# A change to a kernel

A Trainium2 kernel in raw Bass. Each change is traced through the code before it is run; then its result is given, and at the end why.

## The inputs

The reference program's inputs, by name, type and shape:

~~~text
x: float32 [4, 256, 128]
cond_1024: float32 [4, 128]
L0_cond_W_mod: float32 [128, 768]
L0_cond_b_mod: float32 [768]
L0_cond_W_qkv: float32 [128, 3072]
L0_cond_W_out: float32 [1024, 128]
L0_cond_b_out: float32 [128]
L0_cond_W1: float32 [128, 512]
L0_cond_b1: float32 [512]
L0_cond_W2: float32 [512, 128]
L0_cond_b2: float32 [128]
L1_cond_w_norm1: float32 [128]
L1_cond_t1_w1: float32 [128, 128]
L1_cond_t1_b1: float32 [128]
L1_cond_t1_w2: float32 [128, 256]
L1_cond_t1_b2: float32 [256]
L1_cond_w_norm2: float32 [128]
L1_cond_t2_w1: float32 [128, 128]
L1_cond_t2_b1: float32 [128]
L1_cond_t2_w2: float32 [128, 256]
L1_cond_t2_b2: float32 [256]
L1_cond_wq: float32 [128, 128]
L1_cond_bq: float32 [128]
L1_cond_wk: float32 [128, 128]
L1_cond_bk: float32 [128]
L1_cond_wv: float32 [128, 128]
L1_cond_bv: float32 [128]
L1_cond_wo: float32 [128, 128]
L1_cond_bo: float32 [128]
L1_cond_w_gate: float32 [128, 512]
L1_cond_w_up: float32 [128, 512]
L1_cond_w_down: float32 [512, 128]
L2_cond_wi: float32 [128, 128]
L2_cond_ni: float32 [128]
L2_cond_wf: float32 [128, 128]
L2_cond_nf: float32 [128]
L2_cond_wg: float32 [128, 128]
L2_cond_ng: float32 [128]
L2_cond_wo: float32 [128, 128]
L2_cond_no_: float32 [128]
L2_cond_gn: float32 [128]
L2_cond_wm1: float32 [1024, 128]
L2_cond_nm1: float32 [128]
L2_cond_wm2: float32 [128, 512]
L2_cond_nm2: float32 [512]
L2_cond_wa0: float32 [128, 128]
L2_cond_na0: float32 [128]
L2_cond_wa1: float32 [1152, 128]
L2_cond_na1: float32 [128]
L2_cond_wa2: float32 [128, 576]
L2_cond_na2: float32 [576]
L2_cond_wa3: float32 [768, 128]
L2_cond_ba3: float32 [768]
L2_cond_na3: float32 [128]
L2_cond_wr: float32 [768]
L2_cond_wa4: float32 [768, 768]
L2_cond_ba4: float32 [768]
L2_cond_na4: float32 [768]
L3_cond_norm_g: float32 [128]
L3_cond_norm_b: float32 [128]
L3_cond_Wq: float32 [128, 128]
L3_cond_bq: float32 [128]
L3_cond_Wk: float32 [128, 128]
L3_cond_bk: float32 [128]
L3_cond_Wv: float32 [128, 128]
L3_cond_bv: float32 [128]
L3_cond_emb_W: float32 [128, 256]
L3_cond_emb_b: float32 [256]
L3_cond_sn_g: float32 [128]
L3_cond_sn_b: float32 [128]
L3_cond_out_W: float32 [128, 128]
L3_cond_out_b: float32 [128]
~~~

## The kernel

This version passes the check below. Parts that the changes do not touch are left out, as marked.

~~~python
import concourse.bass as bass
import numpy as np
from concourse import mybir
from contextlib import ExitStack
F32 = mybir.dt.float32
BF16 = mybir.dt.bfloat16
F32R = mybir.dt.float32r
ALU = mybir.AluOpType
ACT = mybir.ActivationFunctionType
AX = mybir.AxisListType.X
P = 128
NB, SEQ = 4, 256
QT = SEQ // P
TT_ = NB * QT
TOK = NB * SEQ
H = 16
DH0, DH1 = 64, 8
INNER = H * DH0
FF = 512
ADA = 576
AC = 96
# ... lines 22 to 29 left out
W0, W0N = columns([("mod", 768), ("qkv", 3 * INNER), ("out", INNER), ("w1", FF), ("w2", FF)])
W1, W1N = columns([("t1w1", P), ("t1w2", 2 * P), ("t2w1", P), ("t2w2", 2 * P), ("qkv", 3 * P), ("wo", P),
                   ("gate", FF), ("up", FF), ("down", FF)])
W2, W2N = columns([("wa0", P), ("wa1", 2 * ADA), ("wa3", OUT6), ("wa4", 6 * OUT6), ("wi", P), ("wf", P),
                   ("wg", P), ("wo", P), ("wm1", 2 * FF), ("wm2", FF)])
W3, W3N = columns([("qkv", 3 * P), ("out", P), ("emb", 2 * P)])
COL, COLN = columns([("c", NB), ("b_mod", 6), ("b1", 4), ("t1b1", 1), ("t1b2", 2), ("t2b1", 1), ("t2b2", 2),
                     ("wn1", 1), ("wn2", 1), ("embb", 2), ("ng", 1), ("nb", 1), ("sng", 1), ("snb", 1), ("bk3", 1)])
ROW, ROWN = columns([("gates", 2 * P), ("b_out", P), ("b2", P), ("bqkv1", 3 * P), ("bo1", P), ("ni", P),
# ... lines 39 to 47 left out
def cond_seq_kernel(nc, x, w0, w1, w2, wa2, w3, col, row, adr, tab, out):
    ctx = ExitStack()
    with ctx:
        sems = {}
        def S(name):
            if name not in sems:
                sems[name] = ctx.enter_context(nc.semaphore(name))
            return sems[name]
        def sb(name, shape, dt=F32):
            return ctx.enter_context(nc.sbuf_tensor(name, shape, dt))
        w0s, w1s, w3s = sb("w0s", [P, W0N]), sb("w1s", [P, W1N]), sb("w3s", [P, W3N])
        w2s = sb("w2s", [P, W2N])
        wa2s = sb("wa2s", [AC, 6 * P])
        cols, rows = sb("cols", [P, COLN]), sb("rows", [P, ROWN])
# ... lines 62 to 66 left out
        ones = sb("ones", [P, P])
        halves = sb("halves", [P, 8])
        def part(t, at, name, a=0, b=None):
            s, e = at[name]
            return t[:, s + a:(e if b is None else s + b)]
        xs = sb("xs", [P, TT_, P])
        xn = sb("xn", [P, TT_, P])
        tab_ = sb("tab_", [P, 2 * TT_, P])
        ta, tb = tab_[:, 0:TT_, :], tab_[:, TT_:2 * TT_, :]
        xT = sb("xT", [P, TOK])
        big = sb("big", [P, 4 * TOK])
        bns = sb("bns", [P, TT_, 6])
        mv = sb("mv", [P, TT_, 2])
        rstd = sb("rstd", [P, TT_])
        gates = sb("gates", [P, NB, 2, P])
# ... lines 82 to 87 left out
        def views(area, *named):
            found, n = [], 0
            for shape in named:
                size = int(np.prod(shape))
                v = area[:, n:n + size]
                if len(shape) > 1:
                    names = "abc"[:len(shape)]
                    v = v.rearrange(f"p ({' '.join(names)}) -> p {' '.join(names)}",
                                    **{k: d for k, d in zip(names, shape)})
# ... lines 97 to 102 stand in the diff
        magic = sb("magic", [P, 2])
        wsum = sb("wsum", [P, len(QUANT)])
        wpart = sb("wpart", [P, 6])
# ... lines 106 to 110 left out
        km = sb("km", [P, NB])
        ks = sb("ks", [P, NB])
        def placed(name, shape, dt=F32):
            return ctx_area.enter_context(nc.sbuf_tensor(name, shape, dt))
        with ExitStack() as ctx_area:
# ... lines 116 to 119 left out
            mrow = placed("mrow", [P, 2, SEQ], F32R)
        vtm = vpad[:, 16:].rearrange("p (t h d) -> p t h d", t=TT_, d=32)
        LAYER1_END = 8 * TOK + 16 + TT_ * H * 32 + 4 * P + 2 * SEQ
# ... lines 123 to 129 stand in the diff
        prob, aT = views(big[:, :], (4, QT * SEQ), (8 * SEQ,))
        more, = views(ta.rearrange("p t d -> p (t d)"), (2, QT * SEQ))
# ... lines 132 to 136 left out
        par, fT, fTm = views(area[:, :], (NB, OUT6), (TOK,), (TT_, P))
# ... lines 138 to 148 left out
        yb = tb[:, 6:6 + QT, :]
# ... lines 150 to 160 left out
        bank = [ctx.enter_context(nc.psum_tensor(f"bank{i}", [P, 512], F32)) for i in range(8)]
        bankb = [b[:, :].bitcast(BF16) for b in bank]
        block = ctx.enter_context(nc.Block())
        def row_bc(r, n):
            return r.unsqueeze(1).to_broadcast([r.shape[0], n, r.shape[1]])
        def two(i):
            return bank[i][:, :].rearrange("p (t d) -> p t d", d=P)
        ADA_NAMES = ["wa0", "wa1", "wa2", "wa3", "wa4"]
# ... lines 169 to 174 left out
        NORMS = ["n0a", "n0b", "n1a", "n1b", "n3", "n3y"]
# ... lines 176 to 180 left out
        def half_of(half):
            return range(4 * half, 4 * half + 4)
        def nth(tags, tag, half):
            return 2 * list(tags).index(tag) + half + 1
# ... lines 185 to 218 left out
        M_LAG, PV_LAG, F_LAG = 10, 18, 34
# ... lines 220 to 280 left out
        def m1_bank(u):
            return u if u < 8 else (u - 6) % 8
# ... lines 283 to 288 stand in the diff
            return parts_of(b, i, 1, F32R)
        @block.sync
        def _(sp):
            sp.dma_start(cols[:, :], col).then_inc(S("col_in"), 16)
            sp.dma_start(xs[:, :, :], x.rearrange("(t p) d -> p t d", p=P)).then_inc(S("x_in"), 16)
            sp.dma_start(part(w0s, W0, "mod"), w0[:, 0:768]).then_inc(S("wmod_in"), 16)
            sp.dma_start(tabs[:, :], tab).then_inc(S("tab_in"), 16)
            for i in range(3):
                lo, hi = 768 + i * INNER, 768 + (i + 1) * INNER
                sp.dma_start(w0s[:, lo:hi], w0[:, lo:hi]).then_inc(S(("wq0_in", "wk0_in", "wv0_in")[i]), 16)
            sp.dma_start(rows[:, :], row[0, :].partition_broadcast(P)).then_inc(S("row_in"), 16)
            sp.dma_start(w0s[:, 768 + 3 * INNER:W0N], w0[:, 768 + 3 * INNER:W0N]).then_inc(S("w0_in"), 16)
            sp.dma_start(w1s[:, :], w1).then_inc(S("w1_in"), 16)
            sp.dma_start(w3s[:, :], w3).then_inc(S("w3_in"), 16)
# ... lines 303 to 311 left out
        def _(pool):
# ... lines 313 to 334 left out
            pool.memset(vpad[:, :], 0.0).then_inc(S("v_zero"), 1)
            pool.memset(mcol[:, :, :, :], 0.0).then_inc(S("m_zero"), 1)
            pool.wait_ge(S("v_zero"), 1)
            pool.memset(vtm[:, :, :, DH1:DH1 + 1], 1.0).then_inc(S("v_zero"), 1)
            def deviation(tag, which=(0, 1)):
                n, (eps, width) = dev_index(tag), DEVIATIONS[tag]
                for half in which:
                    r = dev2[:, n, 4 * half:4 * half + 4]
                    if tag in STATS:
                        pool.wait_ge(S("stats"), nth(STATS, tag, half))
                        pool.tensor_scalar(r, mv[:, 4 * half:4 * half + 4, 1], eps, None, ALU.add
                                           ).then_inc(S("variance"), 1)
                    else:
                        pool.wait_ge(S("squared"), nth(SQUARED, tag, half))
                        pool.tensor_scalar(r, sq[:, n, 4 * half:4 * half + 4], 1.0 / width, eps, ALU.mult,
# ... lines 350 to 355 stand in the diff
                j = QI[name]
                src, dst = part(w2s, W2, name), part(l2q, L2Q, name)
                pool.tensor_scalar(src, src, wscale[:, j:j + 1], MAGIC, ALU.mult, ALU.add).then_inc(S("wq_step"), 1)
                pool.wait_ge(S("wq_step"), steps[0] + 1)
                pool.tensor_scalar(src, src, MAGIC, 1.0, ALU.subtract, ALU.min).then_inc(S("wq_step"), 1)
                pool.wait_ge(S("wq_step"), steps[0] + 2)
                steps[0] += 2
                pool.tensor_scalar(dst, src, -1.0, None, ALU.max).then_inc(S("l2q"), 1)
            BEHIND = {"wa0": ("wi", "wf"), "wa1": ("wg", "wo"), "wa2": ("wm1",), "wa3": ("wm2",)}
            pool.wait_ge(S("x_ready"), 2)
# ... lines 366 to 385 left out
        def _(act):
            def acti(o, i, f, **kw):
                return nc.scalar.activation(o, i, f, **kw)
# ... lines 389 to 468 left out
            for i in range(2):
                acti(hid1[:, i, :], bank[3][:, 4 * i:4 * i + 4], ACT.Silu,
                     bias=part(cols, COL, ("t1b1", "t2b1")[i])).then_inc(S("hid1"), 1)
            for half in range(2):
                modulated("n0b", half, lambda b: mod0[:, 4, b:b + 1], lambda b: mod0[:, 3, b:b + 1])
            for u in range(8):
                act.wait_ge(S("m0_hmm"), u + 1)
                j, half = u % 4, u // 4
                acti(big[:, j * TOK + half * 512:j * TOK + half * 512 + 512], bank[u][:, :], ACT.Gelu,
                     bias=part(cols, COL, "b1", j, j + 1)).then_inc(S("m0_h"), 1)
            act.wait_ge(S("x_ready"), 1)
# ... lines 480 to 487 stand in the diff
                    if b >= 2:
                        act.wait_ge(S("a1_part"), 4 * (b - 2) + 2 * (i + 1))
# ... lines 490 to 500 stand in the diff
            act.wait_ge(S("adr_in"), 16)
            acti(SRC["wa0"], SRC["wa0"], ACT.Silu).then_inc(S("silu_row"), 1)
            def ada_square(name):
                n, width = list(ADA_DEVIATIONS).index(name), ADA_DEVIATIONS[name]
                acti(a4[:, 1, 0:width], SRC[name], ACT.Square, accum_out=a4s[:, 2:3]).then_inc(S("ada_square"), 1)
            def ada_result(name, s):
                act.wait_ge(S("ada_worth"), ADA_NAMES.index(name) + 1)
                lo, hi = splits(ADA_SHAPE[name][2])[s]
                act.wait_ge(S("ada_mm"), ada_pieces(name) + s + 1)
                acti(DST[name][:, lo:hi], ring_bank("AP", ADA_NAMES.index(name), s)[0:NB, 0:hi - lo], ACT.Copy,
                     scale=a4s[:, 5:6]
                     ).then_inc(S("ada_piece"), 1)
            def weave(i):
                if i == WEAVE["wa2"] - 1:
                    act.wait_ge(S("ada_piece"), ada_pieces("wa2"))
                    acti(a4[:, 0, 0:ADA], a4[:, 2, 0:ADA], ACT.Silu).then_inc(S("silu_row"), 1)
# ... lines 517 to 632 left out
            def hidden_squares(t):
# ... lines 634 to 636 left out
                m = acti(junk[:, t % 2, :], big[:, t * FF:(t + 1) * FF], ACT.Square,
                         accum_out=sq[:, dev_index("hh"), t:t + 1])
                m.then_inc(S("m2_square"), 1)
                if t % 4 == 3:
                    act.wait_ge(S("m2_square"), t + 1)
                    act.sem_inc(S("squared"), 1)
            def hidden_turned(t):
                act.wait_ge(S("m2_hqT"), t + 1)
                acti(hqT[:, t % 2, :, :], bankb[t % 2][:, 0:512], ACT.Copy).then_inc(S("m2_hqTs"), 1)
            act.wait_ge(S("squared"), 2 * len(SQUARED) - 2)
            for t in range(2 * TT_):
                if t < TT_:
                    act.wait_ge(S("m2_mm"), t + 1)
                    acti(big[:, t * FF:(t + 1) * FF], bank[2 * (t % 2) + 2][:, :], ACT.Silu,
                         scale=am2[:, t // 4, 0, t % 4:t % 4 + 1]).then_inc(S("m2_silu"), 1)
# ... lines 652 to 654 left out
                if 0 <= r < TT_ and r % 2 == 0:
                    act.wait_ge(S("l2_scale"), 7 + r // 4)
                    acti(hidn[:, r, :], hidn[:, r, :], ACT.Copy, scale=qs[:, r // 4, 1, r % 4:r % 4 + 1]
# ... lines 658 to 687 stand in the diff
        def _(pe):
            mm = nc.tensor.matmul
# ... lines 690 to 697 left out
            for b in range(NB):
                for g in range(2):
                    o = (b % 2) * 2 * P + g * P
                    m = mm(bank[1 + b // 2][:, o:o + P], silu_rep[:, b, :],
# ... lines 702 to 707 stand in the diff
                    m = nc.tensor.transpose(two(6 + half)[:, t % 4, :], xn[:, t, :], ident)
                m.then_inc(S("normed_T"), 1)
            normed_T("n0a", 0)
            normed_T("n0a", 1)
            pe.wait_ge(S("identb"), 1)
            def unit(i):
                b, j = i // UNITS, i % UNITS
                if i < 8:
                    pe.wait_ge(S("xT"), (1, 1, 2, 4)[i % 4])
                else:
                    pe.wait_ge(S("xT"), b + 1)
                if i >= 4:
                    pe.wait_ge(S(unit_taken(i - 4 if i < 8 else i - 1)[0]), unit_taken(i - 4 if i < 8 else i - 1)[1])
                if j == 6 and b >= 2:
                    pe.wait_ge(S("a0_y"), b - 1)
                to, rhs = bank[unit_bank(i)], xT[:, b * SEQ:(b + 1) * SEQ]
# ... lines 724 to 760 left out
            def pair_values(p):
# ... lines 762 to 764 left out
                if p >= 1:
                    pe.wait_ge(S("a0_aT"), p)
# ... lines 767 to 772 left out
                if p == TOTAL_STEP - VALUE_LAG:
                    pe.wait_ge(S("wsum"), 1)
# ... lines 775 to 790 stand in the diff
            for s in range(PAIRS + VALUE_LAG + 1):
                units = step_units(s)
# ... lines 793 to 835 left out
            for u in range(8):
                j, half = u % 4, u // 4
                pe.wait_ge(S("xT"), NB + (4 if u >= 4 else 2))
# ... lines 839 to 842 left out
                m.then_inc(S("m0_hmm"), 1)
                if u == 5:
# ... lines 845 to 872 stand in the diff
                    pe.wait_ge(S(before[0]), before[1])
                return ring_bank(*entry)
            def kept_busy(n, to):
# ... lines 876 to 878 left out
            def ada_turn(name):
                n, r = ADA_SHAPE[name][0:2]
                to = ring_enter("AT", ADA_NAMES.index(name), 0)
                kept_busy(TURN_BUSY[name], to[:, 256:512])
                pe.wait_ge(S("ada_row"), 3 * ADA_NAMES.index(name) + 3)
# ... lines 884 to 887 left out
            def ada_product(name, s):
                n, r, width = ADA_SHAPE[name]
                pe.wait_ge(S("ada_qTs"), ADA_NAMES.index(name) + 1)
                pe.wait_ge(S("wq"), pieces_to(name))
                lo, hi = splits(width)[s]
                to = ring_enter("AP", ADA_NAMES.index(name), s)
# ... lines 894 to 904 left out
            def turn_outputs(half):
                pe.wait_ge(S("a1_norm"), 2 * (half + 1))
                to = bank[6] if half else ring_enter("T", 0, 0)
                for t in half_of(half):
                    m = nc.tensor.transpose(to[:, (t % 4) * P:(t % 4 + 1) * P], att1[:, t, :], ident)
                m.then_inc(S("a1_aTmm"), 1)
            def outputs(half):
# ... lines 912 to 919 stand in the diff
                return slice(h % 4 * 32, h % 4 * 32 + 32), h // 4, n // H * SEQ
            def scores1(n):
                to = [ring_enter("S", x, 0) for x in (n, n + 1)]
# ... lines 923 to 929 left out
            def turn_maxima(c):
                pe.wait_ge(S("a1_hl"), c + 1)
                to = ring_enter("M", c, 0)
# ... lines 933 to 966 left out
            def turn_values(b):
                to = ring_enter("F", b, 0)
                kept_busy(6, to[:, :])
                pe.wait_ge(S("a1_av"), b + 1)
                for q in range(QT):
                    for c in range(2):
# ... lines 973 to 979 stand in the diff
                    scores1(i)
                if i < LEAD:
                    kept_busy(4, bank[4][:, :])
                if i % 8 == M_LAG % 8 and 0 <= i - M_LAG < NH:
                    to = turn_maxima((i - M_LAG) // 8)
# ... lines 985 to 1089 left out
            for t in range(TT_ + 1):
# ... lines 1091 to 1098 left out
                if t >= 1:
                    r = t - 1
                    pe.wait_ge(S("m2_hqTs"), r + 1)
                    for c in range(4):
                        m = mm(two(6 + r // 4)[:, r % 4, :], hqT[:, r % 2, c, :], part(l2q, L2Q, "wm2", c * P, (c + 1) * P),
                               start=(c == 0), stop=(c == 3))
                    m.then_inc(S("m2_ymm"), 1)
# ... lines 1106 to 1128 stand in the diff
                pe.wait_ge(S("l3_ctx"), 2 * half + 2)
                for t in half_of(half):
                    m = mm(two(half)[:, t % 4, :], xT[:, t * P:(t + 1) * P], ctx3[:, t // QT, :], start=True, stop=True)
                m.then_inc(S("l3_y"), 1)
            contexts(0)
            contexts(1)
            for half in range(2):
# ... lines 1136 to 1146 stand in the diff
        @block.vector
        def _(dve):
            V = nc.vector
            chain = [0]
            def link(ins):
                chain[0] = chain[0] + 1
                ins.then_inc(S("dve_step"), 1)
                dve.wait_ge(S("dve_step"), chain[0])
            def tt(o, a, b, op=ALU.mult):
                return V.tensor_tensor(o, a, b, op)
            def ts(o, a, s1, s2, op0, op1=ALU.bypass):
                return V.tensor_scalar(o, a, s1, s2, op0, op1) if s2 is not None else V.tensor_scalar(o, a, s1, None, op0)
            def by_tile(v):
                return v.unsqueeze(2).to_broadcast([P, v.shape[1], P])
            def mark(ins):
                chain[0] += 1
                ins.then_inc(S("dve_step"), 1)
                return chain[0]
            def after(step):
                dve.wait_ge(S("dve_step"), step)
            def dev(tag, t):
# ... lines 1168 to 1185 stand in the diff
                for t in half_of(half):
                    m = ts(xn[:, t, :], xs[:, t, :], dev(tag, t), None, ALU.mult)
                m.then_inc(S("normed"), 1)
            def batched(t):
                return t.rearrange("p (b q) d -> p b q d", q=QT)
            def par_of(t, j):
                return par[:, t // QT, j * P:(j + 1) * P]
            def centred(tag, half, j):
                dve.wait_ge(S("stats"), nth(STATS, tag, half))
# ... lines 1195 to 1271 left out
                V.tensor_reduce(nmax[:, c % 2, :, h % 8], ring_bank("S", n, 0)[:, :].rearrange("p (q k) -> p q k", q=QT),
                                AX, ALU.max, negate=True).then_inc(S("a1_max"), 1)
# ... lines 1274 to 1285 left out
            def normalise(b):
# ... lines 1287 to 1289 left out
                src = ring_bank("F", b, 0)[:, :].rearrange("p (q h e) -> p q h e", q=QT, e=16)
# ... lines 1291 to 1308 left out
            def worth0(p):
                dve.wait_ge(S("a0_exp"), 2 * p + 2)
                if p >= 2:
                    dve.wait_ge(S("a0_nrm"), 2 * p - 2)
                at = 2 * p % 4
# ... lines 1314 to 1323 stand in the diff
                    m = V.bn_stats(bns[:, q, :], xs[:, b * QT + q, :])
                link(m)
# ... lines 1326 to 1328 left out
                ts(rstd[:, 0:QT], mv[:, 0:QT, 1], 1e-5, None, ALU.add).then_inc(S("a0_variance"), 1)
# ... lines 1330 to 1335 left out
            def weight_sum(k):
# ... lines 1337 to 1352 left out
                else:
                    r, src = (AC, wa2s[:, :]) if name == "wa2" else (P, part(w2s, W2, name))
# ... lines 1355 to 1402 left out
            dve.sem_inc(S("normed"), 2)
# ... lines 1404 to 1415 left out
            ts(emb3[:, 0, :], emb3[:, 0, :], part(cols, COL, "sng"), None, ALU.mult).then_inc(S("ada_cols"), 1)
            def mlp_out(half):
                dve.wait_ge(S("m0_ymm"), half + 1)
                h4 = slice(4 * half, 4 * half + 4)
                link(tt(ta[:, h4, :], two(half), row_bc(part(rows, ROW, "b2"), 4), ALU.add))
                for b in (2 * half, 2 * half + 1):
                    m = tt(ta[:, 2 * b:2 * b + 2, :], ta[:, 2 * b:2 * b + 2, :], row_bc(gates[:, b, 1, :], QT))
                link(m)
                tt(xs[:, h4, :], xs[:, h4, :], ta[:, h4, :], ALU.add).then_inc(S("x_ready"), 1)
# ... lines 1425 to 1431 stand in the diff
                return tab_.rearrange("p (i t) (h d) -> p t i h d", i=2, d=DH1)[:, t, :, :, lo:hi]
            def table(t, name, lo, hi):
                return part(tabs, TAB, name, t % QT * 2 * DH1, (t % QT + 1) * 2 * DH1)\
                    .rearrange("p (i d) -> p i d", i=2)[:, :, lo:hi].unsqueeze(2).to_broadcast([P, 2, H, hi - lo])
            def heads(v, lo, hi):
                return v.rearrange("p (i h d) -> p i h d", i=2, d=DH1)[:, :, :, lo:hi]
            def low_parts(b):
                for i, x_ in enumerate((ta, tb)):
                    dve.wait_ge(S("a1_hi"), 2 * b + i + 1)
                    tt(lo_of(b, i), x_[:, b * QT:(b + 1) * QT, :].rearrange("p t (h d) -> p (t h) d", d=DH1)
# ... lines 1442 to 1464 stand in the diff
                ts(a4s[:, 4:5], a4s[:, 4:5], 127.0, None, ALU.mult)
                ts(a4s[:, 5:6], a4s[:, 3:4], 1.0 / 127.0, wclip[0:NB, QI[name]:QI[name] + 1], ALU.mult, ALU.mult
                   ).then_inc(S("ada_worth"), 1)
            def weave(i):
                for n, name in enumerate(ADA_NAMES):
# ... lines 1470 to 1476 left out
                    if s == USE:
                        if name == "wa2":
                            dve.wait_ge(S("ada_src"), 1)
                        dve.wait_ge(S("ada_rstd"), list(ADA_DEVIATIONS).index(name) + 1)
# ... lines 1481 to 1495 left out
                    if s == TAKE:
                        dve.wait_ge(S("ada_qT"), n + 1)
                        ts(a4T[0:r, 0:chs, :], ring_bank("AT", n, 0)[0:r, 0:4 * chs].rearrange("p (c b) -> p c b", b=NB), MAGIC, None,
                           ALU.subtract).then_inc(S("ada_qTs"), 1)
# ... lines 1500 to 1508 left out
                if i == WEAVE["wr"] + USE:
                    dve.wait_ge(S("ada_rstd"), 5)
                    V.scalar_tensor_tensor(SRC["wa4"], SRC["wr"], a4s[:, 2:3], part(adrs, ADR, "wr"), ALU.mult,
                                           ALU.mult).then_inc(S("ada_src"), 1)
                    dve.wait_ge(S("ada_src"), 3)
            def attention_out(half):
# ... lines 1515 to 1522 stand in the diff
                    if i % 8 == 7:
                        maxima(i // 8)
                if i % H == (F_LAG + 2) % H and 0 <= i - F_LAG - 2 < NH:
# ... lines 1526 to 1529 left out
            dve.wait_ge(S("x_ready"), 3)
            rms_norm("n1b", 0)
            attention_out(1)
            dve.wait_ge(S("x_ready"), 4)
# ... lines 1534 to 1540 left out
            def mlp_out1(half):
                dve.wait_ge(S("m1_ymm"), half + 1)
                h4 = slice(4 * half, 4 * half + 4)
# ... lines 1544 to 1637 left out
            for t in range(TT_ + 7):
                if t < TT_:
                    hidden(t)
                if 2 <= t < TT_ + 2:
# ... lines 1642 to 1645 left out
                    if r % 4 == 3:
                        last = mark(m)
# ... lines 1648 to 1651 left out
            for half in range(2):
                residual(half, two(6 + half), 1, 5, "m2_ymm", 4 * half + 4)
                dve.wait_ge(S("x_ready"), 9 + half)
                stats(half)
# ... lines 1656 to 1689 stand in the diff
                after(mark(V.tensor_reduce(qmx[:, hs], qh[:, hs, :], AX, ALU.add)))
                after(mark(V.reciprocal(qmx[:, hs], qmx[:, hs])))
                tt(qh[:, hs, :], qh[:, hs, :], by_head(qmx[:, hs])).then_inc(S("l3_qsoft"), 1)
                dve.wait_ge(S("l3_kexp"), 2 * half + 2)
                after(mark(V.reciprocal(ks[:, 2 * half:2 * half + 2], ks[:, 2 * half:2 * half + 2])))
                dve.wait_ge(S("l3_ctxmm"), half + 1)
# ... lines 1696 to 1713 stand in the diff
    pos = np.arange(SEQ, dtype=np.float32)
    inv = (1.0 / (np.float32(10000.0) ** (np.arange(0, DH1, 2, dtype=np.float32) / np.float32(DH1)))).astype(np.float32)
    ang = (pos[:, None] * inv[None, :]).astype(np.float32)
    ang = np.concatenate([ang, ang], axis=1)
    cos, sin = np.cos(ang), np.sin(ang)
    sin[:, :DH1 // 2] *= -1.0
    scale = np.float32(DH1) ** np.float32(-0.5)
    for name, v in (("cos", cos), ("sin", sin)):
        both = np.stack([v * scale, v], axis=1)
        both = both.reshape(QT, P, 2 * DH1).transpose(1, 0, 2).reshape(P, -1)
# ... lines 1724 to 1755 left out
    rows = np.concatenate([bm[2 * P:3 * P], bm[5 * P:], L(0, "b_out"), L(0, "b2"), L(1, "bq"), L(1, "bk"),
                           L(1, "bv"), L(1, "bo"), L(2, "ni"), L(2, "nf"), L(2, "ng"), L(2, "no_"), L(2, "gn"),
                           L(2, "nm1"), L(2, "nm2"), L(3, "bq"), L(3, "bv"), L(3, "out_b"), c.reshape(-1)])
# ... lines 1759 to 1769 left out
~~~

## The check

Each version is built for the chip and then run in the instruction-level simulator with its race detector on. The run must end, and the outputs must be finite and agree with the reference within bounds. A version can fail by a data race, a semaphore race, a deadlock, NaN or inf, wrong values, a read of memory that it has not written, or a refusal by the build. The simulator fills memory that was never written with NaN and refuses most reads of bytes that still belong to an earlier tile. The race detector takes semaphore waits and drains, with what follows from them, as order. Queue order serves between TensorE's matmuls and transposes, except in the row-tile case below; on another engine it does not order a compute instruction's write after an earlier compute instruction's read, whatever the distance. It also counts as data races, when nothing orders them, two engines on one PSUM bank and 32-partition quadrant, reads included; two matmuls from different row tiles of one tiling mode into one bank and quadrant; and two Pool instructions in which different Q7 cores both read or both write the same 16 partitions, the cores being counted from each operand's start partition. A wait on an engine's compute instruction covers its earlier compute instructions. Most reads of SBUF or PSUM bytes last written under another tensor's name are refused, padding included.

## Change 1, to the kernel above

~~~diff
--- before.py
+++ after.py
@@ -97,6 +97,7 @@
                 found.append(v)
                 n += size
             return found
+        w3c = w1s[:, 0:NB * P].rearrange("p (b d) -> p b d", b=NB)
         nmax0, rsum0, rrec0 = sb("nmax0", [P, 4, QT]), sb("rsum0", [P, 4, QT]), sb("rrec0", [P, 4, QT])
         nmax = sb("nmax", [P, 2, QT, 8])
         rrec = sb("rrec", [P, QT, H])
@@ -123,7 +124,7 @@
         AREA = H * SEQ + 8 * SEQ + QT * INNER + 3 * QT * SEQ + 2 * QT * SEQ + QT * INNER + 8 * SEQ
         area = sb("area", [P, AREA])
         areab = area[:, :].bitcast(BF16)
-        qk, turned = views(area[:, LAYER1_END:], (2, 2 * P), (2 * P,))
+        turned, = views(area[:, LAYER1_END:], (2 * P,))
         mcol, = views(w0s[:, TOK:], (2, QT * P))
         mcol = mcol.rearrange("p s (q c) -> p s q c", q=QT)
         qT, kT, vs, pT = views(area[:, :], (2, 8 * SEQ), (2, 8 * SEQ), (2, QT * INNER), (4, QT * SEQ))
@@ -283,6 +284,11 @@
         def part_place(n):
             b, i, c = n // 4, n // 2 % 2, n % 2
             return (qaT, kaT)[i][:, 2 * c:2 * c + 2, b * SEQ:(b + 1) * SEQ]
+        KEPT = (4 * NB - 3, 4 * NB - 1)
+        def part_taken(n):
+            if n in KEPT:
+                return S("a1_kept"), KEPT.index(n) + 1
+            return S("a1_taken"), n + 1 - sum(k < n for k in KEPT)
         def hi_of(b, i, dt=F32R):
             return parts_of(b, i, 0, dt)
         def lo_of(b, i):
@@ -350,6 +356,11 @@
                                            ALU.add).then_inc(S("variance"), 1)
                     pool.wait_ge(S("variance"), nth(DEVIATIONS, tag, half))
                     pool.tensor_tensor(r, r, halves[:, 0:4], ALU.pow).then_inc(S("deviation"), 1)
+            pool.wait_ge(S("cond_mm"), 1)
+            for b in range(NB):
+                m = pool.tensor_tensor(w3c[:, b, :], part(w3s, W3, "out"), part(rows, ROW, "cond", b * P, (b + 1) * P),
+                                       ALU.mult)
+            m.then_inc(S("w3_cond"), 1)
             deviation("n1a")
             steps = [0]
             def whole_weights(name):
@@ -480,8 +491,14 @@
             squares("n1a", 0, lambda t: xs[:, t, :], junk1)
             act.wait_ge(S("ada_cols"), 1)
             modulated("n1a", 0, lambda b: ada1[:, 0, b:b + 1], lambda b: ada1[:, 1, b:b + 1])
+            def values_out(half):
+                act.wait_ge(S("a1_vmm"), half + 1)
+                acti(vtm[:, 4 * half:4 * half + 4, :, 0:DH1], two(half).rearrange("p t (h d) -> p t h d", d=DH1), ACT.Copy
+                     ).then_inc(S("a1_v"), 1)
             act.wait_ge(S("x_ready"), 2)
             squares("n1a", 1, lambda t: xs[:, t, :], junk1)
+            act.wait_ge(S("v_zero"), 2)
+            values_out(0)
             modulated("n1a", 1, lambda b: ada1[:, 0, b:b + 1], lambda b: ada1[:, 1, b:b + 1])
             def high_parts(b):
                 for i, x_ in enumerate((ta, tb)):
@@ -490,11 +507,15 @@
                     acti(hi_of(b, i), x_[:, b * QT:(b + 1) * QT, :].rearrange("p t (h d) -> p (t h) d", d=DH1)
                          .unsqueeze(2).to_broadcast([P, QT * H, 2, DH1]), ACT.Copy).then_inc(S("a1_hi"), 1)
             for b in range(NB + 1):
+                if b == 2:
+                    values_out(1)
                 if b < NB:
                     act.wait_ge(S("a1_rope"), QT * (b + 1))
                     high_parts(b)
                 if b >= 1:
                     for n in range(4 * (b - 1), 4 * b):
+                        if n in KEPT:
+                            continue
                         act.wait_ge(S("a1_part"), n + 1)
                         acti(part_place(n), bank[6 + n % 2][:, :].rearrange("p (g t) -> p g t", g=2), ACT.Copy
                              ).then_inc(S("a1_taken"), 1)
@@ -658,30 +679,41 @@
                          ).then_inc(S("m2_scaled"), 1)
                 if r >= 1:
                     hidden_turned(r - 1)
+            acti(ks[:, 0:1], magic[:, 0:1], ACT.Exp, scale=0.0)
             for half in range(2):
                 modulated("n3", half, lambda b: part(cols, COL, "ng"), lambda b: part(cols, COL, "nb"))
-            for half in range(2):
+            def values3(half):
+                act.wait_ge(S("l3_vmm"), half + 1)
+                acti(big[:, half * 512:half * 512 + 512], bank[4 + half][:, :], ACT.Copy).then_inc(S("l3_v"), 1)
+            def keys3(half):
                 act.wait_ge(S("l3_kmm"), half + 1)
                 acti(fT[:, half * 512:half * 512 + 512], bank[half][:, :], ACT.Identity,
                      bias=part(cols, COL, "bk3")).then_inc(S("l3_k"), 1)
-            for b in range(NB):
-                act.wait_ge(S("l3_kmax"), b // 2 + 1)
-                acti(fT[:, b * SEQ:(b + 1) * SEQ], fT[:, b * SEQ:(b + 1) * SEQ], ACT.Exp, bias=km[:, b:b + 1],
-                     accum_out=ks[:, b:b + 1]).then_inc(S("l3_kexp"), 1)
+            def exp_keys(half):
+                act.wait_ge(S("l3_kmax"), half + 1)
+                for b in (2 * half, 2 * half + 1):
+                    acti(fT[:, b * SEQ:(b + 1) * SEQ], fT[:, b * SEQ:(b + 1) * SEQ], ACT.Exp, bias=km[:, b:b + 1],
+                         accum_out=ks[:, b:b + 1]).then_inc(S("l3_kexp"), 1)
             def exp_queries(half):
                 act.wait_ge(S("l3_qsub"), half + 1)
                 h4 = slice(4 * half, 4 * half + 4)
                 acti(ta[:, h4, :], ta[:, h4, :], ACT.Exp).then_inc(S("l3_qexp"), 1)
-            exp_queries(0)
-            for half in range(2):
+            def keys_turned(half):
                 act.wait_ge(S("l3_kT"), half + 1)
                 acti(tb[:, 4 * half:4 * half + 4, :], two(half), ACT.Copy).then_inc(S("l3_kt"), 1)
+            values3(0)
+            keys3(0)
+            keys3(1)
+            exp_queries(0)
+            exp_keys(0)
+            exp_keys(1)
+            keys_turned(0)
             exp_queries(1)
+            values3(1)
+            keys_turned(1)
             for half in range(2):
                 act.wait_ge(S("l3_qT"), half + 1)
                 acti(xT[:, half * 512:half * 512 + 512], bank[3 + half][:, :], ACT.Copy).then_inc(S("l3_q"), 1)
-                act.wait_ge(S("l3_y"), half + 1)
-                acti(ta[:, 4 * half:4 * half + 4, :], two(half), ACT.Copy).then_inc(S("l3_ys"), 1)
             for half in range(2):
                 modulated("n3y", half, lambda b: emb3[:, 0, b:b + 1], lambda b: emb3[:, 1, b:b + 1], ACT.Silu)
         @block.tensor
@@ -702,6 +734,8 @@
                            part(w0s, W0, "mod", (3 * g + 2) * P, (3 * g + 3) * P), start=True, stop=True)
             m.then_inc(S("gate_mm"), 1)
             pe.wait_ge(S("tab_in"), 16)
+            def row_first(o, name, a=0, b=None):
+                mm(o, ones[0:1, :], part(rows, ROW, name, a, b)[0:1, :], start=True, stop=False)
             def normed_T(tag, half):
                 pe.wait_ge(S("normed"), nth(NORMS, tag, half))
                 for t in half_of(half):
@@ -775,16 +809,21 @@
                     mm(bank[6][:, SEQ:SEQ + len(QUANT)], ones[:, :], wsum[:, :], start=True, stop=True
                        ).then_inc(S("wsum_mm"), 1)
             def result(b):
-                pe.wait_ge(S("w0_in"), 16)
-                pe.wait_ge(S("a0_aT"), 8 * b + 8)
+                last = b == NB - 1
                 if b:
                     pe.wait_ge(S("a0_y"), b)
                 before = min((b + 2) * UNITS + 5, NB * UNITS - 1)
                 pe.wait_ge(S(unit_taken(before)[0]), unit_taken(before)[1])
+                if last:
+                    row_first(bank[7][:, 0:P], "b_out")
+                pe.wait_ge(S("w0_in"), 16)
+                pe.wait_ge(S("a0_aT"), 8 * b + 8)
                 for q in range(QT):
+                    if last and q:
+                        row_first(bank[7][:, q * P:(q + 1) * P], "b_out")
                     for c in range(8):
                         m = mm(bank[7][:, q * P:(q + 1) * P], aT[:, c, q * P:(q + 1) * P],
-                               part(w0s, W0, "out", c * P, (c + 1) * P), start=(c == 0), stop=(c == 7))
+                               part(w0s, W0, "out", c * P, (c + 1) * P), start=(c == 0 and not last), stop=(c == 7))
                 m.then_inc(S("a0_ymm"), 1)
             for i in range(8):
                 unit(i)
@@ -845,28 +884,41 @@
                     down_half("m0_ymm", w0s, W0, "w2", 0, 0, ("m0_h", 4))
             down_half("m0_ymm", w0s, W0, "w2", 1, 1, ("m0_h", 8))
             normed_T("n1a", 0)
-            for t in range(TT_):
+            def turning(t):
+                if t >= 4:
+                    pe.wait_ge(S("a1_qk"), t - 3)
+                row_first(bank[2 + t % 4][:, 0:2 * P], "bqkv1", 0, 2 * P)
                 if t % QT == 0:
                     pe.wait_ge(S("xT"), 2 * NB + t // QT + 1)
-                if t == 4:
-                    pe.wait_ge(S("x_ready"), 2)
-                if t >= 6:
-                    pe.wait_ge(S("a1_qkv"), t - 5)
-                mm(bank[(t + 2) % 6][:, 0:3 * P], xT[:, t * P:(t + 1) * P], part(w1s, W1, "qkv"), start=True,
-                   stop=True).then_inc(S("a1_qkvmm"), 1)
-                if t == 3:
-                    normed_T("n1a", 1)
+                mm(bank[2 + t % 4][:, 0:2 * P], xT[:, t * P:(t + 1) * P], part(w1s, W1, "qkv", 0, 2 * P), start=False,
+                   stop=True).then_inc(S("a1_qkmm"), 1)
+            def values_in(half):
+                pe.wait_ge(S("xT"), 2 * NB + 2 * half + 2)
+                pe.wait_ge(S("x_ready"), half + 1)
+                for t in half_of(half):
+                    row_first(two(half)[:, t % 4, :], "bqkv1", 2 * P, 3 * P)
+                    m = mm(two(half)[:, t % 4, :], xT[:, t * P:(t + 1) * P], part(w1s, W1, "qkv", 2 * P, 3 * P),
+                           start=False, stop=True)
+                m.then_inc(S("a1_vmm"), 1)
+            for t in range(4):
+                turning(t)
+            values_in(0)
+            normed_T("n1a", 1)
+            for t in range(4, TT_):
+                turning(t)
+            values_in(1)
             for n in range(4 * NB):
                 b, i, c = n // 4, n // 2 % 2, n % 2
                 pe.wait_ge(S("a1_lo"), 2 * b + i + 1)
                 if n >= 2:
-                    pe.wait_ge(S("a1_taken"), n - 1)
+                    pe.wait_ge(*part_taken(n - 2))
                 for g in range(2):
                     for t in range(QT):
                         m = nc.tensor.transpose(bank[6 + n % 2][:, g * SEQ + t * P:g * SEQ + (t + 1) * P],
                                                 qka[:, b % 2, i, t, (2 * c + g) * P:(2 * c + g + 1) * P], ident)
                 m.then_inc(S("a1_part"), 1)
-            pe.wait_ge(S("a1_taken"), 4 * NB)
+            pe.wait_ge(*part_taken(4 * NB - 2))
+            pe.wait_ge(*part_taken(4 * NB - 1))
             def ring_enter(*entry):
                 before = ring_free(entry)
                 if before:
@@ -912,8 +964,10 @@
                 pe.wait_ge(S("a1_aT"), half + 1)
                 to = bank[5] if half else ring_enter("O", 0, 0)
                 for t in half_of(half):
+                    if half:
+                        row_first(to[:, (t % 4) * P:(t % 4 + 1) * P], "bo1")
                     m = mm(to[:, (t % 4) * P:(t % 4 + 1) * P], aT1[half][:, (t % 4) * P:(t % 4 + 1) * P],
-                           part(w1s, W1, "wo"), start=True, stop=True)
+                           part(w1s, W1, "wo"), start=not half, stop=True)
                 m.then_inc(S("a1_ymm"), 1)
             def group_of(n):
                 h = head_of(n)
@@ -973,7 +1027,7 @@
                         m = nc.tensor.transpose(to[:, (2 * q + c) * P:(2 * q + c + 1) * P],
                                                 av[:, b % 2, c * SEQ + q * P:c * SEQ + (q + 1) * P], ident)
                 m.then_inc(S("a1_fT"), 1)
-            pe.wait_ge(S("a1_qkv"), TT_)
+            pe.wait_ge(S("a1_v"), 2)
             pe.wait_ge(S("picks"), 1)
             for i in range(0, ROUNDS, 2):
                 if i < NH:
@@ -1106,23 +1160,33 @@
             pe.wait_ge(S("x_ready"), 10)
             for half in range(2):
                 normed_T("n3", half)
+            def queries_values(half):
+                pe.wait_ge(S("xT"), 4 * NB + 2 * half + 2)
+                for i, tag in ((0, "l3_qmm"), (1, "l3_vmm")):
+                    for t in half_of(half):
+                        m = mm(two(2 + 2 * i + half)[:, t % 4, :], xT[:, t * P:(t + 1) * P],
+                               part(w3s, W3, "qkv", i * P, (i + 1) * P), start=True, stop=True)
+                    m.then_inc(S(tag), 1)
+            queries_values(0)
             for half in range(2):
                 pe.wait_ge(S("xT"), 4 * NB + 2 * half + 2)
                 mm(bank[half][:, :], part(w3s, W3, "qkv", 2 * P, 3 * P), xT[:, half * 512:half * 512 + 512],
                    start=True, stop=True).then_inc(S("l3_kmm"), 1)
-            for t in range(TT_):
-                mm(bank[2 + t // 2][:, (t % 2) * 2 * P:(t % 2 + 1) * 2 * P], xT[:, t * P:(t + 1) * P],
-                   part(w3s, W3, "qkv", 0, 2 * P), start=True, stop=True).then_inc(S("l3_qv"), 1)
+            queries_values(1)
             for half in range(2):
                 pe.wait_ge(S("l3_kexp"), 2 * half + 2)
                 half_T("l3_kT", lambda t: fT[:, t * P:(t + 1) * P], half, half)
             def contexts(half):
                 pe.wait_ge(S("l3_kt"), half + 1)
                 pe.wait_ge(S("l3_v"), half + 1)
+                pe.wait_ge(S("l3_qsub"), half + 1)
                 for b in (2 * half, 2 * half + 1):
                     for k in range(QT):
                         m = mm(two(2 + 3 * half)[:, b, :], tb[:, b * QT + k, :], big[:, (b * QT + k) * P:(b * QT + k + 1) * P],
-                               start=(k == 0), stop=(k == QT - 1))
+                               start=(k == 0), stop=False)
+                    for k in range(QT):
+                        m = mm(two(2 + 3 * half)[:, b, :], tb[:, b * QT + k, :], part(rows, ROW, "bqv3", P, 2 * P),
+                               start=False, stop=(k == QT - 1))
                 m.then_inc(S("l3_ctxmm"), 1)
             def by_contexts(half):
                 pe.wait_ge(S("l3_q"), half + 1)
@@ -1136,11 +1200,12 @@
                 pe.wait_ge(S("l3_qsoft"), half + 1)
                 half_T("l3_qT", lambda t: ta[:, t, :], half, 3 + half)
                 by_contexts(half)
+            pe.wait_ge(S("w3_cond"), 1)
             for half in range(2):
                 normed_T("n3y", half)
             for t in range(TT_):
                 pe.wait_ge(S("xT"), 5 * NB + t // QT + 1)
-                m = mm(two(t // 4)[:, t % 4, :], xT[:, t * P:(t + 1) * P], part(w3s, W3, "out"),
+                m = mm(two(t // 4)[:, t % 4, :], xT[:, t * P:(t + 1) * P], w3c[:, t // QT, :],
                        start=True, stop=True)
                 if t % 4 == 3:
                     m.then_inc(S("l3_omm"), 1)
@@ -1168,18 +1233,18 @@
                 return dev2[:, dev_index(tag), t:t + 1]
             def wait_dev(tag, half):
                 dve.wait_ge(S("deviation"), nth(DEVIATIONS, tag, half))
-            def stats(half, src=xs):
+            def stats(half, src=lambda t: xs[:, t, :]):
                 for t in half_of(half):
-                    m = V.bn_stats(bns[:, t, :], src[:, t, :])
+                    m = V.bn_stats(bns[:, t, :], src(t))
                 after(mark(m))
                 for t in half_of(half):
                     m = V.bn_aggr(mv[:, t, :], bns[:, t, :])
                 m.then_inc(S("stats"), 1)
-            def layer_norm(tag, half, src=xs):
+            def layer_norm(tag, half, src=lambda t: xs[:, t, :]):
                 wait_dev(tag, half)
                 dve.wait_ge(S("stats"), nth(STATS, tag, half))
                 for t in half_of(half):
-                    m = ts(xn[:, t, :], src[:, t, :], mv[:, t, 0:1], dev(tag, t), ALU.subtract, ALU.mult)
+                    m = ts(xn[:, t, :], src(t), mv[:, t, 0:1], dev(tag, t), ALU.subtract, ALU.mult)
                 m.then_inc(S("normed"), 1)
             def rms_norm(tag, half):
                 wait_dev(tag, half)
@@ -1314,10 +1379,14 @@
                 V.reciprocal(rrec0[:, at:at + 2, :], rsum0[:, at:at + 2, :]).then_inc(S("a0_rec"), 1)
             def batch_out(b):
                 dve.wait_ge(S("a0_ymm"), b + 1)
-                tt(yb[:, :, :], bank[7][:, 0:QT * P].rearrange("p (q d) -> p q d", q=QT),
-                   row_bc(part(rows, ROW, "b_out"), QT), ALU.add).then_inc(S("a0_y"), 1)
-                dve.wait_ge(S("a0_y"), b + 1)
-                link(tt(yb[:, :, :], yb[:, :, :], row_bc(gates[:, b, 0, :], QT)))
+                src = bank[7][:, 0:QT * P].rearrange("p (q d) -> p q d", q=QT)
+                if b < NB - 1:
+                    tt(yb[:, :, :], src, row_bc(part(rows, ROW, "b_out"), QT), ALU.add).then_inc(S("a0_y"), 1)
+                    dve.wait_ge(S("a0_y"), b + 1)
+                    src = yb[:, :, :]
+                link(tt(yb[:, :, :], src, row_bc(gates[:, b, 0, :], QT)))
+                if b == NB - 1:
+                    dve.sem_inc(S("a0_y"), 1)
                 xb = xs[:, b * QT:(b + 1) * QT, :]
                 link(tt(xb, xb, yb[:, :, :], ALU.add))
                 for q in range(QT):
@@ -1425,7 +1494,6 @@
             mlp_out(0)
             rms_norm("n1a", 0)
             mlp_out(1)
-            dve.wait_ge(S("v_zero"), 2)
             V.tensor_copy(picks[:, :, :], part(tabs, TAB, "pick").unsqueeze(2).to_broadcast([P, 4, P])
                           ).then_inc(S("picks"), 1)
             def roped(t, lo=0, hi=DH1):
@@ -1442,23 +1510,24 @@
                        .unsqueeze(2).to_broadcast([P, QT * H, 2, DH1]), hi_of(b, i, F32), ALU.subtract
                        ).then_inc(S("a1_lo"), 1)
             for t in range(TT_):
-                dve.wait_ge(S("a1_qkvmm"), t + 1)
-                tt(vtm[:, t, :, 0:DH1], bank[(t + 2) % 6][:, 2 * P:3 * P].rearrange("p (h d) -> p h d", d=DH1),
-                   part(rows, ROW, "bqkv1", 2 * P, 3 * P).rearrange("p (h d) -> p h d", d=DH1), ALU.add)
-                tt(qk[:, t % 2, :], bank[(t + 2) % 6][:, 0:2 * P], part(rows, ROW, "bqkv1", 0, 2 * P),
-                   ALU.add).then_inc(S("a1_qkv"), 1)
-                dve.wait_ge(S("a1_qkv"), t + 1)
-                tt(roped(t), heads(qk[:, t % 2, :], 0, 8), table(t, "cos", 0, 8))
+                dve.wait_ge(S("a1_qkmm"), t + 1)
+                qk = bank[2 + t % 4][:, 0:2 * P]
+                tt(roped(t), heads(qk, 0, 8), table(t, "cos", 0, 8))
                 if t >= 1:
                     dve.wait_ge(S("a1_rope"), t)
-                tt(heads(turned, 0, 4), heads(qk[:, t % 2, :], 4, 8), table(t, "sin", 0, 4))
-                link(tt(heads(turned, 4, 8), heads(qk[:, t % 2, :], 0, 4), table(t, "sin", 4, 8)))
+                tt(heads(turned, 0, 4), heads(qk, 4, 8), table(t, "sin", 0, 4))
+                tt(heads(turned, 4, 8), heads(qk, 0, 4), table(t, "sin", 4, 8)).then_inc(S("a1_qk"), 1)
+                dve.wait_ge(S("a1_qk"), t + 1)
                 tt(roped(t), roped(t), heads(turned, 0, 8), ALU.add).then_inc(S("a1_rope"), 1)
                 if t % QT == 1 and t > QT:
                     low_parts(t // QT - 1)
                 if t == 1:
                     rms_norm("n1a", 1)
             low_parts(NB - 1)
+            for n in KEPT:
+                dve.wait_ge(S("a1_part"), n + 1)
+                V.tensor_copy(part_place(n), bank[6 + n % 2][:, :].rearrange("p (g t) -> p g t", g=2)
+                              ).then_inc(S("a1_kept"), 1)
             def row_factors(name):
                 link(ts(a4s[:, 3:4], a4s[:, 3:4], 1e-5, None, ALU.max))
                 link(V.reciprocal(a4s[:, 4:5], a4s[:, 3:4]))
@@ -1515,8 +1584,10 @@
                 dve.wait_ge(S("a1_ymm"), half + 1)
                 h4 = slice(4 * half, 4 * half + 4)
                 src = (bank[5] if half else ring_bank("O", 0, 0))[:, :].rearrange("p (t d) -> p t d", d=P)
-                link(tt(xn[:, h4, :], src, row_bc(part(rows, ROW, "bo1"), 4), ALU.add))
-                tt(xs[:, h4, :], xs[:, h4, :], xn[:, h4, :], ALU.add).then_inc(S("x_ready"), 1)
+                if half == 0:
+                    link(tt(xn[:, h4, :], src, row_bc(part(rows, ROW, "bo1"), 4), ALU.add))
+                    src = xn[:, h4, :]
+                tt(xs[:, h4, :], xs[:, h4, :], src, ALU.add).then_inc(S("x_ready"), 1)
             for i in range(ROUNDS):
                 if i < NH:
                     top(i)
@@ -1656,34 +1727,28 @@
             for half in range(2):
                 layer_norm("n3", half)
             cond = part(rows, ROW, "cond").rearrange("p (b d) -> p b d", d=P)
-            after(mark(tt(fTm[:, 0:NB, :], cond, row_bc(part(rows, ROW, "out_b"), NB))))
-            dve.wait_ge(S("normed"), nth(NORMS, "n3", 1))
-            for half in range(2):
-                h4, b2 = slice(4 * half, 4 * half + 4), slice(2 * half, 2 * half + 2)
-                m = tt(batched(xs[:, h4, :]), batched(xs[:, h4, :]),
-                       fTm[:, b2, :].unsqueeze(2).to_broadcast([P, 2, QT, P]), ALU.add)
-            start = mark(m)
-            for half in range(2):
+            summed = mark(tt(fTm[:, 0:NB, :], cond, row_bc(part(rows, ROW, "out_b"), NB)))
+            def heads_of(half):
+                return slice(half * 4 * H, (half + 1) * 4 * H)
+            def by_head(v):
+                return v.unsqueeze(2).to_broadcast([P, 4 * H, DH1])
+            qh = ta[:, :, :].rearrange("p t (h d) -> p (t h) d", d=DH1)
+            def keys_top(half):
                 dve.wait_ge(S("l3_k"), half + 1)
                 V.tensor_reduce(km[:, 2 * half:2 * half + 2],
                                 fT[:, half * 512:half * 512 + 512].rearrange("p (b t) -> p b t", b=2), AX, ALU.max,
                                 negate=True).then_inc(S("l3_kmax"), 1)
-            qh = ta[:, :, :].rearrange("p t (h d) -> p (t h) d", d=DH1)
-            def heads_of(half):
-                return slice(half * 4 * H, (half + 1) * 4 * H)
-            def by_head(v):
-                return v.unsqueeze(2).to_broadcast([P, 4 * H, DH1])
-            for half in range(2):
+            def queries_top(half):
                 hs = heads_of(half)
-                for t in half_of(half):
-                    dve.wait_ge(S("l3_qv"), t // 2 * 2 + 2)
-                    src = bank[2 + t // 2][:, (t % 2) * 2 * P:(t % 2 + 1) * 2 * P]
-                    tt(big[:, t * P:(t + 1) * P], src[:, P:2 * P], part(rows, ROW, "bqv3", P, 2 * P), ALU.add)
-                    m = tt(ta[:, t, :], src[:, 0:P], part(rows, ROW, "bqv3", 0, P), ALU.add)
-                m.then_inc(S("l3_v"), 1)
-                dve.wait_ge(S("l3_v"), half + 1)
+                dve.wait_ge(S("l3_qmm"), half + 1)
+                link(tt(ta[:, 4 * half:4 * half + 4, :], two(2 + half), row_bc(part(rows, ROW, "bqv3", 0, P), 4), ALU.add))
                 after(mark(V.tensor_reduce(qmx[:, hs], qh[:, hs, :], AX, ALU.max)))
                 tt(qh[:, hs, :], qh[:, hs, :], by_head(qmx[:, hs]), ALU.subtract).then_inc(S("l3_qsub"), 1)
+            dve.wait_ge(S("normed"), nth(NORMS, "n3", 1))
+            queries_top(0)
+            keys_top(0)
+            keys_top(1)
+            queries_top(1)
             for half in range(2):
                 hs = heads_of(half)
                 dve.wait_ge(S("l3_qexp"), half + 1)
@@ -1696,18 +1761,23 @@
                 for b in (2 * half, 2 * half + 1):
                     V.scalar_tensor_tensor(ctx3[:, b, :], two(2 + 3 * half)[:, b, :], ks[:, b:b + 1], part(tabs, TAB, "blocks"),
                                            ALU.mult, ALU.mult).then_inc(S("l3_ctx"), 1)
-            for half in range(2):
-                dve.wait_ge(S("l3_ys"), half + 1)
-                stats(half, ta)
-            for half in range(2):
-                layer_norm("n3y", half, ta)
+            def product3(t):
+                return two(t // 4)[:, t % 4, :]
+            for half in range(2):
+                dve.wait_ge(S("l3_y"), half + 1)
+                stats(half, product3)
+            for half in range(2):
+                layer_norm("n3y", half, product3)
+            after(summed)
+            for half in range(2):
+                h4, b2 = slice(4 * half, 4 * half + 4), slice(2 * half, 2 * half + 2)
+                start = mark(tt(batched(xs[:, h4, :]), batched(xs[:, h4, :]),
+                                fTm[:, b2, :].unsqueeze(2).to_broadcast([P, 2, QT, P]), ALU.add))
             after(start)
             for half in range(2):
                 dve.wait_ge(S("l3_omm"), half + 1)
                 h4 = slice(4 * half, 4 * half + 4)
-                link(tt(batched(ta[:, h4, :]), batched(two(half)),
-                        cond[:, 2 * half:2 * half + 2, :].unsqueeze(2).to_broadcast([P, 2, QT, P])))
-                tt(ta[:, h4, :], ta[:, h4, :], xs[:, h4, :], ALU.add).then_inc(S("result"), 1)
+                tt(ta[:, h4, :], two(half), xs[:, h4, :], ALU.add).then_inc(S("result"), 1)
 def shape_tables():
     at, n = columns(TABLES)
     t = np.zeros((P, n), np.float32)
~~~

### Trace

1. The hunks in order.
- `w3c`: view of `w1s[:, 0:512]`.
- `qk` removed, `turned` moved to the start of `area[:, LAYER1_END:]`.
- `KEPT`/`part_taken`: semaphores `a1_kept`, `a1_taken`.
- Pool: four products into `w3c`, `w3_cond`.
- ACT: `values_out` (banks 0, 1 to `vtm`, `a1_v`); parts 13 and 15 skipped.
- ACT layer 3: dummy Exp into `ks`, `values3`, new order, `l3_ys` removed.
- PE: `row_first`; `result` on bank 7; `turning` on banks 2 to 5; `values_in` on banks 0, 1; `outputs(1)` on bank 5; `queries_values` on banks 2 to 5; bias matmuls in `contexts`; `w3c` in the last product.
- DVE: callable `src`, `batch_out`, rope from PSUM, two part copies, `attention_out`, layer 3 order, PSUM reads through `product3`.

2. `w3c` against the weights it covers. `W1` begins t1w1 0:128, t1w2 128:384, t2w1 384:512, so 512 columns end exactly where t2w2 starts, and "qkv" at 768 is untouched. Do readers remain? Pool first runs `pool.wait_ge(S("cond_mm"), 1)`. The increments of `cond_mm`, and the waits on `row_in` and `w3_in`, stand in left-out lines, so this stays partly open. The four products use one input from `w3s` and one from `rows`, all SBUF, which is legal for Pool. The last increments `w3_cond`; PE waits for 1, which covers the three before it. Column scaling of the weight gives cond·(x·W), so the algebra holds.

3. `row_first` has K = 1 with `start=True`. The Trainium skill's PSUM page states that such a matmul clears the written bits of its whole bank over the quadrants, not the data. Bank 7: q=0 bias, eight adds with `start=False`; then q=1 bias clears bits, but q=0 is finished and keeps its data. The same holds for `outputs(1)`, four slices of bank 5, and `values_in`, four slices each. No group is left open across a clear. All start at partition 0, so these are not different row tiles of one mode.

4. `result(3)` issues its bias before `a0_aT`, but after `a0_y` ≥ 3 and `unit_taken(before)`. Those are the printed waits that free bank 7. `a0_y` ≥ 3 also follows a DVE read of `rows`, so its load is ordered. On DVE, `link` waits, then `sem_inc(S("a0_y"), 1)` gives 4. The count stays 4.

5. `turning`: t=0..3 use banks 2..5. Gelu read them, and `down_half` waits for `m0_h` 8 first. t=4 waits `a1_qk` ≥ 1, t=7 waits ≥ 4; the increment is on the last of three DVE reads of that bank. `values_in(half)` waits `x_ready` ≥ half+1, after `mlp_out(half)` read bank half. DVE inputs are one PSUM and one SBUF tensor, which the PSUM page permits.

6. Does the rope lose an order with `qk`? t=0 writes `roped(0)` after `a1_qkmm` 1, which follows xT, hence `rms_norm("n1a", 0)` and the `mlp_out(0)` reads of `ta`. Then `a1_qk` 1 covers all earlier DVE work, including the read by `mlp_out(1)` before tile 4 is written. `turned` is rewritten at t only after `a1_rope` ≥ t, and read only after `a1_qk` ≥ t+1. All closed.

7. `values_out`: ACT waits `v_zero` 2, moved from DVE, then `a1_vmm`. PE waits `a1_v` 2 before the scores, and so inherits the Pool memsets. For banks 2..5, PE has also waited for `a1_kept` 2, after every DVE rope read. Cycle check: ACT blocks on `a1_vmm` 1 before `modulated("n1a", 1)`; PE reaches it needing xT 10 and `x_ready` 1 only. At b=2 ACT needs `a1_vmm` 2; PE's t=7 needs `a1_qk` 4, reached by DVE before `low_parts(0)` at t=3, and `a1_hi` 1, 2 come at b=0. No cycle.

8. Parts. KEPT is (13, 15). n=14 waits part 12: `a1_taken` 13. n=15 waits part 13: `a1_kept` 1. The end waits `a1_taken` 14 and `a1_kept` 2; ACT increments 16−2 = 14 times, DVE twice. ACT still waits `a1_part` 13 and 15 for n=12, 14. DVE copies after `low_parts(3)`, waiting `a1_part` 14 then 16; PE's part 15 needs only the first copy. Bank 7's former reader, n=11, is closed by `a1_taken` 12.

9. Layer 3 order. PE: qv(0), k(0), k(1), qv(1), kT(0), kT(1), contexts. ACT: v0, k0, k1, exp q0, exp k0, k1, turned 0, exp q1, v1, turned 1. DVE: q0, k0, k1, q1, then the half loop. exp q0 needs `l3_qsub` 1, from DVE's first block. kT(1) needs `l3_kexp` 4, before turned 0. DVE half 0 needs `l3_ctxmm` 1, for which `l3_kt` 1, `l3_v` 1 and `l3_qsub` 1 suffice. It ends.

10. Banks there: q in 2, 3, v in 4, 5, k in 0, 1. contexts(0) rewrites bank 2 after `l3_qsub` 1; contexts(1) bank 5 after `l3_v` 2. qT goes to banks 3 and 4: `l3_qsub` 2 and `l3_v` 1 are already met. The bias term Σ k·b uses `tb` with broadcast `rows`, correct for unbiased v. The dummy Exp writes `ks[:, 0:1]`; the real one follows `l3_kmax`, which follows a later ACT instruction, so the two writes are ordered.

11. `product3` reads banks 0, 1. The last products overwrite bank 0 after xT 21, which follows `normed`, whose increment is after the PSUM reads; bank 1 likewise at t=4. `summed` is waited for before `fTm` is read, and `start` before `xs`. `ta` is rewritten after `l3_omm`, behind PE's transposes of it. The printed callers match the callable `src`.

12. `attention_out(1)` drops `link`: `xs[:, 4:8]` was last read by DVE many waits earlier, and `a1_ymm` 2 follows. Closed.

13. No fault follows from the printed lines. The forecast is a pass, with the left-out `cond_mm` lines as the remaining doubt.

Verdict before the run: it passes the check (chance of passing: 77 in 100).

### Result

The version passed the check. It also gave the right result on a Trainium2 chip.

## Why change 1 passed

A near version failed with a data race:

~~~text
PsumBankConflict: PSUM bank conflict (core 0): Activation READ(bank2) and the earlier DVE READ(bank2) both use PSUM bank 2, partitions 0-31, and nothing orders them: the earlier instruction is DVE instruction #288 and engine Activation is only synchronized with DVE instructions through #284.
Prior Instruction I-4755 : DVE TensorTensor out=[dt.float32@area_set+13332:[[14848, 128], [8, 32], [1, 4]]] in=[dt.float32@bank2_set:[[512, 128], [8, 32], [1, 4]], dt.float32@tabs_set+36:[[847, 128], [8, 2], [0, 16], [1, 4]]] op=AluOpType.mult  update:S[a1_qk]++1
[cut]
~~~

From that version to this one (the hunks that bear on the fault; 7 others are left out):

~~~diff
--- before.py
+++ after.py
@@ -486,13 +492,12 @@
             act.wait_ge(S("ada_cols"), 1)
             modulated("n1a", 0, lambda b: ada1[:, 0, b:b + 1], lambda b: ada1[:, 1, b:b + 1])
-            def values_out(t):
-                act.wait_ge(S("a1_qkvmm"), t + 1)
-                acti(vtm[:, t, :, 0:DH1], bank[(t + 2) % 6][:, 2 * P:3 * P].rearrange("p (h d) -> p h d", d=DH1), ACT.Copy
+            def values_out(half):
+                act.wait_ge(S("a1_vmm"), half + 1)
+                acti(vtm[:, 4 * half:4 * half + 4, :, 0:DH1], two(half).rearrange("p t (h d) -> p t h d", d=DH1), ACT.Copy
                      ).then_inc(S("a1_v"), 1)
             act.wait_ge(S("x_ready"), 2)
             squares("n1a", 1, lambda t: xs[:, t, :], junk1)
             act.wait_ge(S("v_zero"), 2)
-            for t in range(4):
-                values_out(t)
+            values_out(0)
             modulated("n1a", 1, lambda b: ada1[:, 0, b:b + 1], lambda b: ada1[:, 1, b:b + 1])
             def high_parts(b):
@@ -503,7 +508,6 @@
                          .unsqueeze(2).to_broadcast([P, QT * H, 2, DH1]), ACT.Copy).then_inc(S("a1_hi"), 1)
             for b in range(NB + 1):
-                if 2 <= b < NB:
-                    values_out(2 * b)
-                    values_out(2 * b + 1)
+                if b == 2:
+                    values_out(1)
                 if b < NB:
                     act.wait_ge(S("a1_rope"), QT * (b + 1))
@@ -680,9 +684,6 @@
                 modulated("n3", half, lambda b: part(cols, COL, "ng"), lambda b: part(cols, COL, "nb"))
             def values3(half):
-                act.wait_ge(S("l3_qv"), 4 * half + 4)
-                for k in (2 * half, 2 * half + 1):
-                    m = acti(big[:, 2 * k * P:2 * (k + 1) * P].rearrange("p (t d) -> p t d", t=2),
-                             bank[2 + k][:, :].rearrange("p (t d) -> p t d", t=2)[:, :, P:2 * P], ACT.Copy)
-                m.then_inc(S("l3_v"), 1)
+                act.wait_ge(S("l3_vmm"), half + 1)
+                acti(big[:, half * 512:half * 512 + 512], bank[4 + half][:, :], ACT.Copy).then_inc(S("l3_v"), 1)
             def keys3(half):
                 act.wait_ge(S("l3_kmm"), half + 1)
@@ -884,17 +885,27 @@
             down_half("m0_ymm", w0s, W0, "w2", 1, 1, ("m0_h", 8))
             normed_T("n1a", 0)
-            for t in range(TT_):
-                if t == 4:
-                    pe.wait_ge(S("x_ready"), 2)
-                if t >= 6:
-                    pe.wait_ge(S("a1_qk"), t - 5)
-                    pe.wait_ge(S("a1_v"), t - 5)
-                row_first(bank[(t + 2) % 6][:, 0:3 * P], "bqkv1")
+            def turning(t):
+                if t >= 4:
+                    pe.wait_ge(S("a1_qk"), t - 3)
+                row_first(bank[2 + t % 4][:, 0:2 * P], "bqkv1", 0, 2 * P)
                 if t % QT == 0:
                     pe.wait_ge(S("xT"), 2 * NB + t // QT + 1)
-                mm(bank[(t + 2) % 6][:, 0:3 * P], xT[:, t * P:(t + 1) * P], part(w1s, W1, "qkv"), start=False,
-                   stop=True).then_inc(S("a1_qkvmm"), 1)
-                if t == 3:
-                    normed_T("n1a", 1)
+                mm(bank[2 + t % 4][:, 0:2 * P], xT[:, t * P:(t + 1) * P], part(w1s, W1, "qkv", 0, 2 * P), start=False,
+                   stop=True).then_inc(S("a1_qkmm"), 1)
+            def values_in(half):
+                pe.wait_ge(S("xT"), 2 * NB + 2 * half + 2)
+                pe.wait_ge(S("x_ready"), half + 1)
+                for t in half_of(half):
+                    row_first(two(half)[:, t % 4, :], "bqkv1", 2 * P, 3 * P)
+                    m = mm(two(half)[:, t % 4, :], xT[:, t * P:(t + 1) * P], part(w1s, W1, "qkv", 2 * P, 3 * P),
+                           start=False, stop=True)
+                m.then_inc(S("a1_vmm"), 1)
+            for t in range(4):
+                turning(t)
+            values_in(0)
+            normed_T("n1a", 1)
+            for t in range(4, TT_):
+                turning(t)
+            values_in(1)
             for n in range(4 * NB):
                 b, i, c = n // 4, n // 2 % 2, n % 2
@@ -1152,7 +1163,9 @@
             def queries_values(half):
                 pe.wait_ge(S("xT"), 4 * NB + 2 * half + 2)
-                for t in half_of(half):
-                    mm(bank[2 + t // 2][:, (t % 2) * 2 * P:(t % 2 + 1) * 2 * P], xT[:, t * P:(t + 1) * P],
-                       part(w3s, W3, "qkv", 0, 2 * P), start=True, stop=True).then_inc(S("l3_qv"), 1)
+                for i, tag in ((0, "l3_qmm"), (1, "l3_vmm")):
+                    for t in half_of(half):
+                        m = mm(two(2 + 2 * i + half)[:, t % 4, :], xT[:, t * P:(t + 1) * P],
+                               part(w3s, W3, "qkv", i * P, (i + 1) * P), start=True, stop=True)
+                    m.then_inc(S(tag), 1)
             queries_values(0)
             for half in range(2):
@@ -1497,6 +1511,6 @@
                        ).then_inc(S("a1_lo"), 1)
             for t in range(TT_):
-                dve.wait_ge(S("a1_qkvmm"), t + 1)
-                qk = bank[(t + 2) % 6][:, 0:2 * P]
+                dve.wait_ge(S("a1_qkmm"), t + 1)
+                qk = bank[2 + t % 4][:, 0:2 * P]
                 tt(roped(t), heads(qk, 0, 8), table(t, "cos", 0, 8))
                 if t >= 1:
@@ -1728,10 +1741,6 @@
             def queries_top(half):
                 hs = heads_of(half)
-                for t in half_of(half):
-                    dve.wait_ge(S("l3_qv"), t + 1)
-                    m = tt(ta[:, t, :], bank[2 + t // 2][:, (t % 2) * 2 * P:(t % 2) * 2 * P + P],
-                           part(rows, ROW, "bqv3", 0, P), ALU.add)
-                m.then_inc(S("l3_qb"), 1)
-                dve.wait_ge(S("l3_qb"), half + 1)
+                dve.wait_ge(S("l3_qmm"), half + 1)
+                link(tt(ta[:, 4 * half:4 * half + 4, :], two(2 + half), row_bc(part(rows, ROW, "bqv3", 0, P), 4), ALU.add))
                 after(mark(V.tensor_reduce(qmx[:, hs], qh[:, hs, :], AX, ALU.max)))
                 tt(qh[:, hs, :], qh[:, hs, :], by_head(qmx[:, hs]), ALU.subtract).then_inc(S("l3_qsub"), 1)
~~~

The rule: the Trainium skill's PSUM page says ScalarE and VectorE may not touch one bank and 32-partition quadrant at once, reads included and at disjoint columns too; the check says the same.

In the near version one matmul put q, k and v of tile t into `bank[(t + 2) % 6]`. ACT copied v out of columns 256:384, DVE roped from columns 0:256, and both waited only on PE's `a1_qkvmm`. The message shows this on bank 2: a DVE read with `update:S[a1_qk]++1` and an ACT read synchronized with DVE only through #284. Likely tile 0, with #284 the `x_ready` step of `mlp_out(1)`.

The passing version gives each reader its own banks. `turning` writes `bank[2 + t % 4]`, read by DVE alone, while `values_in` writes `two(half)`, banks 0 and 1, read by `values_out`. DVE's earlier reads of those, in `mlp_out`, are closed by `pe.wait_ge(S("x_ready"), half + 1)`, then `a1_vmm`. The same split in layer 3 puts queries in banks 2 and 3 and values in 4 and 5; the part of the message shown says nothing about that half of the near version.

Before change 1 DVE read both parts itself.

The trace in hindsight. Step 5 with step 7 decided it: `turning` on banks 2 to 5, `values_in` on 0 and 1, `x_ready` before the rewrite. Step 10 gives the same split in layer 3. The ACT-against-DVE read conflict was never put as a question, though the bank numbers written down close it. Step 13 left the `cond_mm` lines, on which the Pool write into `w1s[:, 0:512]` waits, as the remaining doubt. Step 2 rested on left-out lines for `cond_mm`, `row_in` and `w3_in`; the pass settles that doubt for the simulator, and the right result on the chip agrees with it.

To carry over. When a copy out of PSUM moves from VectorE to ScalarE, check whether the other engine still reads that bank and quadrant, since disjoint columns and reads on both sides do not prevent the collision.
